# A change to a kernel

A Trainium2 kernel in raw Bass. Each change is traced through the code before it is run; then its result is given, and at the end why.

## The inputs

From the reference program:

~~~python
kernel_name = 'mk_adj_ffn_d2_adj_r2_9bbc05'
~~~

The reference program's inputs, by name, type and shape:

~~~text
x: float32 [4096, 128]
adj: float32 [4096, 4096]
L0_gnn_W: float32 [128, 128]
L0_ffn_W_fx: float32 [512, 128]
L0_ffn_b_fx: float32 [512]
L0_ffn_W_x: float32 [512, 128]
L0_ffn_b_x: float32 [512]
L0_ffn_W_slice: float32 [64, 64]
L0_ffn_b_slice: float32 [64]
L0_ffn_temperature: float32 [1, 8, 1, 1]
L0_ffn_hy_in_w: float32 [1168, 512]
L0_ffn_hy_conv_w: float32 [640, 3]
L0_ffn_hy_conv_b: float32 [640]
L0_ffn_hy_dt_bias: float32 [8]
L0_ffn_hy_A_log: float32 [8]
L0_ffn_hy_D: float32 [8]
L0_ffn_hy_fcD_w: float32 [8, 512]
L0_ffn_hy_norm_w: float32 [512]
L0_ffn_hy_out_w: float32 [512, 512]
L0_ffn_out_w: float32 [128, 512]
L0_ffn_out_b: float32 [128]
L1_gnn_h0: float32 [4096, 128]
L1_gnn_a: float32 [256, 1]
L1_gnn_temp: float32 [5]
L1_ffn_route_id: int32 [64]
L1_ffn_Wi: float32 [256, 128]
L1_ffn_bi: float32 [256]
L1_ffn_Wr: float32 [2, 16, 256, 256]
L1_ffn_br: float32 [2, 16, 256]
L1_ffn_Ws: float32 [2, 1, 256, 256]
L1_ffn_bs: float32 [2, 1, 256]
L1_ffn_Wo: float32 [128, 256]
L1_ffn_bo: float32 [128]
~~~

## The kernel

This version passes the check below. Parts that the changes do not touch are left out, as marked.

~~~python
from contextlib import ExitStack
import numpy as np
import concourse.bass as bass
from concourse import mybir
F32 = mybir.dt.float32
BF16 = mybir.dt.bfloat16
U8 = mybir.dt.uint8
F8 = mybir.dt.float8e4
I32 = mybir.dt.int32
ALU = mybir.AluOpType
ACT = mybir.ActivationFunctionType
AX = mybir.AxisListType
RMAX = bass.bass_isa.ReduceOp.max
P = 128
N = 4096
F = 128
NT = N // P
BANK = 512
NB = N // BANK
HALF = N // 2
EPS = 1e-5
H = 8
G = 64
HG = H * G
DI = 512
# ... lines 26 to 29 left out
HID = 256
# ... lines 31 to 34 left out
MARK = 64.0
MARK_F8 = 2.0
class Chain:
    def __init__(self, eng, sem):
        self.eng, self.sem, self.n, self.turn, self.start = eng, sem, 0, 0, 0
# ... lines 40 to 48 left out
class Core:
    def __init__(self, nc, args, out):
        self.nc, self.args, self.out, self.chain = nc, args, out, None
    def stage(self, name):
        return Stage(self, name)
    def own(self, dve):
        self.chain = self.chain or Chain(dve, self.ctx.enter_context(self.nc.semaphore("dve_own")))
        return self.chain
class Stage:
    def __init__(self, core, name):
        self.core, self.nc, self.name, self.ctx = core, core.nc, name, ExitStack()
# ... lines 60 to 63 left out
    def sb(self, name, shape, dt=F32):
        return self.ctx.enter_context(self.nc.sbuf_tensor(f"{self.name}_{name}", shape, dt))
    def ps(self, name, shape, dt=F32):
        return self.ctx.enter_context(self.nc.psum_tensor(f"{self.name}_{name}", shape, dt))
    def sem(self, name):
        return self.core.ctx.enter_context(self.nc.semaphore(f"{self.name}_{name}"))
# ... lines 70 to 79 left out
def token_statistics(nc, dve, own, stats, mean, var_eps, x=None):
    if x is not None:
        with dve.Fori(0, NT // 4) as i:
            own.enter(i, 1)
            for b in range(4):
                t = 4 * i + b
                last = nc.vector.bn_stats(stats[:, bass.ds(t, 1), :], x[:, bass.ds(t, 1), :])
            own(last)
            own.leave(NT // 4)
    mean_e, m2_e, mean_o, m2_o = (stats[:, :, k] for k in (1, 2, 4, 5))
    own(nc.vector.tensor_tensor(mean[:, :], mean_e, mean_o, ALU.add))
    nc.vector.tensor_tensor(mean_o, mean_e, mean_o, ALU.subtract)
    own(nc.vector.tensor_tensor(m2_e, m2_e, m2_o, ALU.add))
    nc.vector.tensor_scalar(mean[:, :], mean[:, :], 0.5, None, ALU.mult)
    own(nc.vector.scalar_tensor_tensor(out=m2_o, in0=mean_o, scalar=F / 4, in1=mean_o, op0=ALU.mult, op1=ALU.mult))
    own(nc.vector.tensor_tensor(m2_e, m2_e, m2_o, ALU.add))
    own(nc.vector.tensor_scalar(var_eps[:, :], m2_e, 1.0 / F, EPS, ALU.mult, ALU.add))
def constants(core, pool, made):
    nc = core.nc
    nc.gpsimd.memset(core.ident[:, :], 0.0).then_inc(made, 1)
    pool.wait_ge(made, 1)
    nc.gpsimd.affine_select(out=core.ident[:, :], in_=core.ident[:, :], compare_op=ALU.not_equal,
                            fill=1.0, base=0, pattern=[[-1, P]], channel_multiplier=1).then_inc(made, 1)
    pool.wait_ge(made, 2)
def split3(nc, own, parts, src, rest):
    own(nc.vector.tensor_copy(parts[0], src))
    own(nc.vector.tensor_tensor(rest, src, parts[0], ALU.subtract))
    own(nc.vector.tensor_copy(parts[1], rest))
# ... lines 108 to 116 stand in the diff
            at += n
            return words[0:rows, at - n:at]
        self.w_x = take(G, H * F).rearrange("p (h f) -> p h f", h=H)
        self.w_sliceT = take(G, G)
        self.b_xT = take(G, H)
        self.first = take(G, H)
        self.b_slice = take(1, G)
        self.temp = take(P, H)
        self.r_temp = take(P, H)
        self.loaded = st.sem("slice_loaded")
        self.prepared = st.sem("slice_prepared")
        self.multiplied = st.sem("slice_multiplied")
        self.read = st.sem("slice_read")
    def load(self, sp):
        a = self.core.args
        for dst, src in ((self.w_x, a["L0_ffn_W_x"].rearrange("(h p) f -> p h f", p=G)), (self.w_sliceT, a["L0_ffn_W_sliceT"]),
                         (self.b_xT, a["L0_ffn_b_xT"]), (self.b_slice, a["L0_ffn_b_slice"].unsqueeze(0)),
                         (self.temp, a["L0_ffn_temperature"].partition_broadcast(P))):
            sp.dma_start(dst, src).then_inc(self.loaded, 16)
    def prepare(self, dve, own):
        nc = self.core.nc
        dve.wait_ge(self.loaded, 16 * 5)
        own(nc.vector.tensor_copy(self.first, self.w_x[:, :, 0]))
        own(nc.vector.tensor_tensor(self.w_x, self.w_x, bcast_mid(self.first, F), ALU.subtract))
        nc.vector.tensor_copy(self.w_x[:, :, 0], self.b_xT).then_inc(self.prepared, 1)
        own(nc.vector.tensor_scalar(self.temp, self.temp, 1e-6, None, ALU.max))
        own(nc.vector.reciprocal(self.r_temp, self.temp))
    def multiply(self, pe):
# ... lines 145 to 156 stand in the diff
        own(nc.vector.tensor_tensor(wc[0:1], wc[0:1], bcast_mid(self.r_temp[0:1, :], G), ALU.mult))
# ... lines 158 to 192 stand in the diff
    below = st.sb("below", [P, NT])
    mean = st.sb("mean", [P, NT])
    var_eps = st.sb("var_eps", [P, NT])
# ... lines 196 to 204 stand in the diff
    total_ready = st.sem("total_ready")
# ... lines 206 to 214 stand in the diff
    projected = st.sem("projected")
    scaled = st.sem("scaled")
    added = st.sem("added")
    evac = rows[:, 0, 0:2 * BANK].rearrange("p (b n) -> p b n", b=2)
    act_out = rows[:, 1, 0:2 * BANK].rearrange("p (b n) -> p b n", b=2)
# ... lines 220 to 225 stand in the diff
            constants(core, pool, made)
# ... lines 227 to 259 stand in the diff
                nc.scalar.activation(root[:, t:t + 1], var_eps[:, t:t + 1], ACT.Sqrt,
                                     scale=core.rowsum[:, t:t + 1]).then_inc(root_ready, 1)
            def evacuate(k):
                act.wait_ge(bank_done, k + 1)
                nc.scalar.activation(evac[:, k % 2, :], core.acc[:, k, :], ACT.Copy).then_inc(evacuated, 1)
            def scale_bank(k):
                act.wait_ge(projected, k + 1)
                if k >= 2:
                    act.wait_ge(added, k - 1)
                for q in range(GROUP):
                    t = GROUP * k + q
                    ins = nc.scalar.activation(act_out[:, k % 2, q * P:(q + 1) * P], core.acc[:, k, q * P:(q + 1) * P], ACT.Relu, scale=d[:, t:t + 1])
                ins.then_inc(scaled, 1)
            nc.scalar.activation(d_root[:, :], core.rowsum[:, :], ACT.Sqrt).then_inc(root_ready, 1)
            for k in range(2):
                evacuate(k)
            act.wait_ge(total_ready, NT + 1)
            for k in range(NB):
                scale_bank(k)
                if k + 2 < NB:
                    evacuate(k + 2)
        @block.vector
# ... lines 282 to 288 stand in the diff
                    ins = nc.vector.tensor_copy(below[32 * b:32 * b + 32, GROUP * s:GROUP * s + GROUP],
# ... lines 290 to 302 stand in the diff
                dve.sem_inc(total_ready, 1)
                dve.wait_ge(root_ready, t + 1)
                own(nc.vector.reciprocal(scale[:, t:t + 1], root[:, t:t + 1]))
                if t >= 2:
                    dve.wait_ge(cols_used, 2 * (t - 2) + 2)
# ... lines 308 to 337 stand in the diff
            def end_bank(k):
                dve.wait_ge(scaled, k + 1)
                nc.vector.tensor_tensor(xg[:, k, :], xg[:, k, :], act_out[:, k % 2, :], ALU.add).then_inc(added, 1)
                dve.wait_ge(added, k + 1)
                for q in range(GROUP):
                    nc.vector.bn_stats(core.stats[:, GROUP * k + q, :], core.x[:, GROUP * k + q, :])
            for k in range(NB):
                end_bank(k)
        @block.tensor
        def _(pe):
            acc = core.acc
            slices.multiply(pe)
            def project(k):
                pe.wait_ge(evacuated, k + 1)
# ... lines 352 to 381 stand in the diff
                if k == AHEAD:
                    pe.wait_ge(w_ready, 1)
                if k > AHEAD:
                    project(k - AHEAD - 1)
Q = 4
def slice_gather(core, st):
    nc = core.nc
    mean = st.sb("mean", [P, NT])
    var_eps = st.sb("var_eps", [P, NT])
    root = st.sb("root", [P, NT])
# ... lines 392 to 397 left out
    total = st.sb("total", [P, 2, 2 * H])
# ... lines 399 to 423 left out
    def steps(eng, step, own=None, per=0):
# ... lines 425 to 435 left out
    with st.block() as block:
        @block.sync
        def _(sp):
            for b in range(2):
                sp.sem_inc(sw_stored[b], 16)
                sp.sem_inc(swT_stored[b], 16)
            sp.dma_start(core.x_kept, core.x[:, :, :]).then_inc(x_stored, 16)
            core.mixer_weights.load(sp, core.args)
# ... lines 444 to 458 left out
        def _(act):
# ... lines 460 to 481 left out
            nc.scalar.activation(root[:, :], var_eps[:, :], ACT.Sqrt).then_inc(rooted, 1)
# ... lines 483 to 485 left out
        def _(dve):
            own = core.own(dve)
            def normalise(u, m):
                dve.wait_ge(gathered_pair, u + 1)
                for q in range(2):
                    t = 2 * u + q
                    ins = nc.vector.tensor_scalar(xn[:, m, q, 1:F], column(core.x, t)[:, 1:F], mean[:, bass.ds(t, 1)],
# ... lines 493 to 498 left out
            def divide(u, b):
                dve.wait_ge(exped, u + 3)
                own(nc.vector.tensor_reduce(total[:, b, :], heads(e[:, b, :]), AX.X, ALU.add))
                own(nc.vector.reciprocal(inv[:, b, :], total[:, b, :]))
# ... lines 503 to 512 left out
            dve.sem_inc(sw_ready, 2)
            token_statistics(nc, dve, own, core.stats, mean, var_eps)
            dve.sem_inc(rooted, 1)
# ... lines 516 to 525 left out
        def _(pe):
# ... lines 527 to 531 left out
            def products(u, b):
# ... lines 533 to 547 left out
            def step(k, m, inside=False):
                if inside or k < pairs:
                    products(k, m % 2)
# ... lines 551 to 554 left out
            pe.sem_inc(gathered_pair, 4)
            pe.sem_inc(exped, 2)
            pe.sem_inc(swT_ready, 1)
# ... lines 558 to 562 left out
class MixerWeights:
    LOADS = 12
    def __init__(self, st):
        self.in_wT = st.sb("in_wT", [P, 4, NPROJ])
        self.w_fxT = st.sb("w_fxT", [P, DI])
        self.w_fx0 = st.sb("w_fx0", [P, DI])
        self.conv_w = st.sb("conv_w", [P, CH, 3])
        self.conv_b = st.sb("conv_b", [P, CH])
        self.dt_bias = st.sb("dt_bias", [P, H])
        self.a_pos = st.sb("a_pos", [P, H])
        self.d_skip = st.sb("d_skip", [G, H])
        self.fcdT = st.sb("fcdT", [P, 4, H])
        self.norm_w = st.sb("norm_w", [P, 4])
        self.out_wT = st.sb("out_wT", [P, 4, F])
        self.out_b8 = st.sb("out_b8", [P, F])
        self.loaded = st.sem("mixer_loaded")
        self.row_taken = st.sem("mixer_row_taken")
        self.bias_in = st.sem("mixer_bias_in")
    def load(self, sp, a):
        loads = ((self.w_fxT[:, :], a["L0_ffn_W_fxT"]), (self.w_fx0[:, :], a["L0_ffn_W_fxT"][0, :].partition_broadcast(P)),
                 (self.in_wT[:, :, :], a["L0_ffn_hy_in_wT"].rearrange("(k p) n -> p k n", p=P)),
                 (self.conv_w[:, :, :], a["conv_w"]), (self.conv_b[:, :], a["conv_b"]),
                 (self.dt_bias[:, :], a["L0_ffn_hy_dt_bias"].partition_broadcast(P)),
                 (self.a_pos[:, :], a["L0_ffn_hy_A_log"].partition_broadcast(P)),
                 (self.d_skip[:, :], a["L0_ffn_hy_D"].partition_broadcast(G)),
# ... lines 588 to 590 left out
                 (self.out_b8[:, :], a["L0_ffn_out_b"].partition_broadcast(P)))
        assert len(loads) == self.LOADS
        for dst, src in loads:
            sp.dma_start(dst, src).then_inc(self.loaded, 16)
    def prepare(self, core, pool):
        nc = core.nc
        pool.wait_ge(self.loaded, 16 * self.LOADS)
# ... lines 598 to 601 left out
        pool.dma_start(self.w_fxT[0:1, :], core.args["L0_ffn_b_fx"].unsqueeze(0)).then_inc(self.bias_in, 16)
        pool.wait_ge(self.bias_in, 16)
PAIRS = NT // 2
SW_RING = 4
PAIR_ORDER = [PAIRS - 2, PAIRS - 1] + list(range(PAIRS - 2))
# ... lines 607 to 610 left out
STORE_SLOT = {i: slot for i, slot in zip([k for k in range(PAIRS) if k not in STAYING], (0, 1, 2, 3, 0, 1, 2, 3, 1, 2, 3, 1))}
# ... lines 612 to 618 left out
def mixer(core, st):
    nc, a = core.nc, core.args
# ... lines 621 to 626 left out
    words = core.x[:, :, :].rearrange("p t f -> p (t f)")
    at = 0
    def take(n, rows=P):
        nonlocal at
        at += n
        return words[0:rows, at - n:at]
# ... lines 633 to 645 left out
    xc = words[:, xpad_at:xpad_at + CH * G].rearrange("p (c t) -> p c t", c=CH)
    c_pad = st.sb("c_pad", [G, G + 2])
    after = st.sb("after", [P, G])
# ... lines 649 to 660 left out
    ps = [st.ps(f"ps{k}", [P, BANK]) for k in range(6)]
# ... lines 662 to 675 left out
    with st.block() as block:
        @block.sync
        def _(sp):
# ... lines 679 to 684 left out
            sp.dma_start(core.coef[:, :], a["L1_gnn_temp"].partition_broadcast(P)).then_inc(core.coef_in, 16)
# ... lines 686 to 794 left out
        def _(act):
            done = 0
            def keep_turned(tiles):
                nonlocal done
                for n in range(done, done + tiles):
                    if n in STAYING:
                        g, c = divmod(PAIR_ORDER[n], 2)
                        kept = core.first_swT[:, 1 - g, 2 * c + 1, :, :].rearrange("p k n -> p (k n)")
                    else:
                        kept = swT[STORE_SLOT[n]]
# ... lines 805 to 807 left out
                    nc.scalar.activation(kept, turn_ps[:, n % 2, :], ACT.Copy).then_inc(swT_ready, 1)
# ... lines 809 to 831 left out
        def _(pe):
            mm, tr = nc.tensor.matmul, nc.tensor.transpose
            done = 0
            def turn(tiles):
                nonlocal done
                for n in range(done, done + tiles):
# ... lines 838 to 840 left out
                    for k in range(4):
                        last = tr(turn_ps[:, n % 2, k * P:(k + 1) * P], slots[n % SW_RING][:, k * P:(k + 1) * P], core.ident[:, :])
                    last.then_inc(turned, 1)
                done += tiles
            for k in range(4):
                last = tr(ps[0][:, k * P:(k + 1) * P], core.scaled[:, k, :], core.ident[:, :])
            last.then_inc(by_tensor, 1)
            turn(TURNS[0])
            pe.wait_ge(by_vector, GT_READY)
            for k in range(4):
                last = mm(ps[2][:, k * P:(k + 1) * P], w_fxT[:, k * P:(k + 1) * P], gT[:, k, :], start=True, stop=True)
            last.then_inc(by_tensor, 1)
# ... lines 853 to 855 left out
            for d in range(2):
                for k in range(4):
                    last = mm(ps[1][d * G:(d + 1) * G, 0:H], stT[:, k, :], in_wT[:, k, base + d * H:base + (d + 1) * H], start=k == 0, stop=k == 3)
            last.then_inc(by_tensor, 1)
            for c in (4, 0, 1, 2, 3):
                lo = DI + c * P
                for k in range(4):
                    last = mm(ps[4][:, c * G:(c + 1) * G], in_wT[:, k, lo:lo + P], stT[:, k, :], start=k == 0, stop=k == 3)
            last.then_inc(by_tensor, 1)
            turn(TURNS[2])
            for k in range(4):
                last = mm(ps[3][0:G, :], stT[:, k, :], in_wT[:, k, 0:DI], start=k == 0, stop=k == 3)
            last.then_inc(by_tensor, 1)
# ... lines 869 to 877 left out
            for d in range(2):
                for k in range(4):
                    last = mm(ps[5][d * G:(d + 1) * G, k * P:(k + 1) * P], xc[:, k, :], core.ident[:, :], start=True, stop=True)
            last.then_inc(by_tensor, 1)
            turn(TURNS[5])
            pe.wait_ge(by_vector, MIX_READY)
            for h in range(H):
                last = mm(ps[2][0:G, h * G:(h + 1) * G], decay[:, h, :], xdt[:, h * G:(h + 1) * G], start=True, stop=True)
            last.then_inc(by_tensor, 1)
            turn(TURNS[6])
            pe.wait_ge(by_vector, Y_READY)
            for k in range(4):
                last = tr(ps[4][:, k * G:(k + 1) * G], y[:, k * P:(k + 1) * P], core.ident[0:G, 0:G])
            last.then_inc(by_tensor, 1)
# ... lines 892 to 894 left out
            for m in range(4):
                for k in range(4):
                    last = mm(ps[0][:, m * G:(m + 1) * G], hy_outT[:, k, m * P:(m + 1) * P], ygT[:, k, :], start=k == 0, stop=k == 3)
            last.then_inc(by_tensor, 1)
            turn(TURNS[8])
            pe.wait_ge(by_vector, OTT_READY)
            for k in range(4):
                for s in range(2):
                    part = slice(s * G, (s + 1) * G)
                    last = mm(ps[3][part, k * F:(k + 1) * F], otT[part, k, :], out_wT[part, k, :], start=True, stop=True)
            last.then_inc(by_tensor, 1)
# ... lines 906 to 908 left out
        core.scaled = st.sb("scaled", [P, 4, F])
        core.sw = st.sb("sw", [P, 2, 2 * HG])
        core.coef_in = core.late.sem("coef_in")
        core.first_in = [core.late.sem(f"first_in{g}") for g in range(2)]
        core.x_back = [core.late.sem(f"x_back{k}") for k in range(2)]
        core.mixer_weights = MixerWeights(st)
# ... lines 915 to 918 left out
def scatter_and_factors(core, st):
    nc, a = core.nc, core.args
# ... lines 921 to 929 left out
    diag = st.sb("diag", [P, 2, BANK])
# ... lines 931 to 935 left out
    rows_ps = st.ps("rows_ps", [P, 2, BANK])
# ... lines 937 to 955 left out
    with st.block() as block:
        @block.sync
        def _(sp):
            sp.dma_start(a_rows[:, :, :].rearrange("p k f -> p (k f)"), a["L1_gnn_a"].partition_broadcast(P)).then_inc(a_in, 16)
            for g in range(2, NB):
# ... lines 961 to 968 left out
        def _(pool):
            for g in range(NB):
# ... lines 971 to 977 left out
        def _(act):
# ... lines 979 to 996 left out
            def copy_rows(g):
                act.wait_ge(rows_done, g + 1)
                act.wait_ge(scattered, 2)
                nc.scalar.activation(core.r_rows[:, g * BANK:(g + 1) * BANK], rows_ps[:, g % 2, :], ACT.Copy).then_inc(rows_copied, 1)
            act.wait_ge(core.coef_in, 16)
            for k in range(NB + 1):
# ... lines 1003 to 1008 left out
                if k < NB:
                    roots(k)
            nc.scalar.activation(core.coef[:, :], core.coef[:, :], ACT.Exp, scale=-1.0).then_inc(exped, 1)
            diagonals(NB - 1)
            act.wait_ge(expo_ready, 1)
            nc.scalar.activation(expo[:, 0:3, :], expo[:, 0:3, :], ACT.Exp).then_inc(exped, 1)
            for c in range(2):
                part = core.r_rows[:, c * N // 4:(c + 1) * N // 4]
                act.wait_ge(rows_raised, c + 1)
                nc.scalar.activation(part, part, ACT.Exp, scale=SLOPE - 1.0).then_inc(exped, 1)
            for g in range(NB - 2, NB):
                copy_rows(g)
            act.wait_ge(exped, 4)
            act.wait_ge(rows_copied, NB)
        @block.vector
        def _(dve):
            own = core.own(dve)
            def add(g):
# ... lines 1027 to 1031 left out
                for t in range(4 * g, 4 * g + 4):
                    ins = nc.vector.bn_stats(core.stats[:, t, :], core.x[:, t, :])
                own(ins)
                for t in range(4 * g, 4 * g + 4):
                    ins = nc.vector.bn_aggr(mv[:, t, :], core.stats[:, t, :])
# ... lines 1037 to 1043 left out
            def products(g):
# ... lines 1045 to 1054 left out
            for k in range(NB + 1):
                if k >= 1:
                    invert(k - 1)
                if k < NB:
                    add(k)
                if k >= 1:
                    products(k - 1)
            dve.wait_ge(by_vector, 2 * NB)
            own(nc.vector.tensor_reduce(top[:, :], feats[:, 1, :], AX.X, ALU.max))
            dve.sem_inc(top_ready, 1)
# ... lines 1065 to 1069 left out
            dve.sem_inc(expo_ready, 1)
            dve.wait_ge(rows_copied, NB // 2)
            for c in range(2):
                part = core.r_rows[:, c * N // 4:(c + 1) * N // 4]
# ... lines 1074 to 1080 left out
            nc.vector.tensor_scalar(core.token[:, :, MARK_HIGH], high, MARK, None, ALU.mult)
            dve.wait_ge(normed, NB)
# ... lines 1083 to 1088 left out
        def _(pe):
            def scatter(g):
# ... lines 1091 to 1095 left out
                for q in range(4):
                    for k in range(4):
                        part = core.first_swT[:, 1 - g, q, k, :] if g < 2 else swT[:, g % 2, q // 2, q % 2, k, :]
                        last = nc.tensor.matmul(out_ps[:, g % 2, q, :], part, core.way_back[:, k, :],
                                                start=k == 0, stop=k == 3)
                last.then_inc(scattered, 1)
            def products(g):
# ... lines 1103 to 1107 left out
            for k in range(NB + 3):
                if k < NB:
                    scatter(k)
                if k >= 3:
                    products(k - 3)
HIGH, LOW, NEG_HIGH, MARK_HIGH = range(4)
RING = 3
# ... lines 1115 to 1117 left out
ACC_BANKS = (((0, 1, 2, 3), (6, 7, 0, 1)), ((4, 5, 6, 7), (0, 1, 2, 3)))
SUM_BANKS = ((4, 5), (2, 3))
# ... lines 1120 to 1127 left out
def turn_sums(core, kept, half):
    for q in range(8):
        ins = core.nc.tensor.transpose(core.psum[:, SUM_BANKS[half][q // 4], (q % 4) * P:(q % 4 + 1) * P],
                                       kept[:, q * P:(q + 1) * P], core.ident[:, :])
    return ins
def add_sums(core, half):
    nc = core.nc
    lo = SUM_BANKS[half][0]
    for k in range(2):
        v = core.psum[:, lo:lo + 2, :].rearrange("p c (u g w) -> p c u g w", u=4, g=4)[:, :, :, 2 * k:2 * k + 2, :]
# ... lines 1138 to 1142 left out
def attention_passes(core, st):
    nc, a = core.nc, core.args
    z = st.sb("z", [P, RING, HALF])
    lower = st.sb("lower", [P, LOWER_RING * HALF], U8)
    sums_kept = lower[:, 0:2 * HALF].bitcast(F32)
    old = lower[:, 0:2 * HALF].bitcast(F32).rearrange("p (b k f) -> p b k f", b=4, k=2)
    acc_kept = st.sb("acc_kept", [P, HALF])
# ... lines 1150 to 1176 left out
    parts = st.sb("parts", [P, 3, 2, NT], BF16)
# ... lines 1178 to 1182 left out
    second_rows = core.r_rows[:, HALF:N]
# ... lines 1184 to 1186 left out
    with st.block() as block:
        @block.sync
        def _(sp):
# ... lines 1190 to 1193 left out
            for t in range(done_tiles):
# ... lines 1195 to 1197 left out
                if t >= 12:
                    sp.wait_ge(z_ready, LAST_HALF + OLD_TILES + 8)
                    g = t - 12
                    rows = slice((done_tiles + 4 * g) * P, (done_tiles + 4 * g + 4) * P)
                    sp.dma_start(core.old_x[:, g, :, :], natural(core.x_dram[rows, :])).then_inc(core.old_in[g], 16)
                    sp.dma_start(core.old_h[:, g, :, :], natural(a["L1_gnn_h0"][rows, :])).then_inc(core.old_in[g], 16)
# ... lines 1204 to 1228 left out
        def _(act):
            def keep_sums_of(p, half, chunks):
                for k in chunks:
                    nc.scalar.activation(acc_kept[:, k * BANK:(k + 1) * BANK], core.psum[:, ACC_BANKS[p][half][k], :],
# ... lines 1233 to 1237 left out
            for n in range(UNITS):
# ... lines 1239 to 1263 left out
                if n == 0:
                    for k in range(4):
                        piece = slice(k * BANK, (k + 1) * BANK)
# ... lines 1267 to 1289 left out
        def _(dve):
            own = core.own(dve)
            inv, rowsum = core.inv_z, core.half_u2
            def weigh(n):
# ... lines 1294 to 1296 left out
                nc.vector.scalar_tensor_tensor(out=zn, in0=zn, scalar=core.token[:, j, HIGH:HIGH + 1],
                                               in1=core.mask[:, j, half * HALF:(half + 1) * HALF], op0=ALU.add, op1=ALU.mult).then_inc(z_ready, 1)
            def compare(n):
# ... lines 1300 to 1304 left out
                nc.vector.tensor_scalar(lower[:, at:at + HALF], z[:, n % RING, :], core.token[:, j, MARK_HIGH:MARK_HIGH + 1], MARK,
                                        ALU.is_gt, ALU.mult).then_inc(lower_ready, 1)
            def keep_sums(half):
                lo = SUM_BANKS[half][0]
                dve.wait_ge(sums_used, NT * (half + 1))
                nc.vector.tensor_copy(sums_kept, core.psum[:, lo:lo + 2, :].rearrange("p c n -> p (c n)")).then_inc(sums_copied, 1)
            def take_sums(half):
# ... lines 1312 to 1314 left out
                dve.sem_inc(sums_added, 1)
                own(nc.vector.tensor_tensor(squares[:, tiles], core.two[:, 1, tiles], core.r[:, tiles], ALU.mult))
                own(nc.vector.tensor_tensor(squares[:, tiles], squares[:, tiles], core.two[:, 0, tiles], ALU.add))
            def make_features(u, part):
                tiles = slice(8 * u, 8 * u + 8)
                v = core.psum[:, FEATURE_BANKS[u]:FEATURE_BANKS[u] + 2, :].rearrange("p c (q f) -> p (c q) f", q=4)
                if part == 0:
# ... lines 1322 to 1329 left out
                    dve.sem_inc(share_ready, 1)
# ... lines 1331 to 1333 left out
                if part in (2, 3):
                    lo = 4 * (part - 2)
                    dve.wait_ge(x_scaled, 8 * u + lo + 4)
# ... lines 1337 to 1343 left out
                    if part == 3:
                        dve.sem_inc(unit_read, 1)
                    own(nc.vector.tensor_scalar(clamped, core.x[:, some, :], THRESH, -THRESH, ALU.min, ALU.max))
                    own(nc.vector.tensor_tensor(core.x[:, some, :], core.x[:, some, :], clamped, ALU.subtract))
                    if part == 3:
                        dve.sem_inc(features_ready, 1)
# ... lines 1350 to 1359 left out
            def weigh_first():
                for k in range(4):
                    piece = slice(k * BANK, (k + 1) * BANK)
                    dve.wait_ge(above_first, k + 1)
                    nc.vector.scalar_tensor_tensor(out=z[:, 0, piece], in0=z[:, 0, piece], scalar=core.token[:, 0, HIGH:HIGH + 1],
                                                   in1=core.mask[:, 0, piece], op0=ALU.add, op1=ALU.mult).then_inc(z_ready if k == 3 else z_first, 1)
# ... lines 1366 to 1376 left out
            for n in range(UNITS):
# ... lines 1378 to 1399 left out
                if n in finish_at:
# ... lines 1401 to 1406 left out
                    dve.sem_inc(old_used, 1)
# ... lines 1408 to 1411 left out
                    nc.vector.bn_aggr(core.mv[:, t, :], core.stats[:, t, :]).then_inc(counted, 1)
# ... lines 1413 to 1434 left out
                if n == BIAS_COPY:
                    dve.wait_ge(core.bias_done, 1)
                    nc.vector.tensor_copy(core.bias.rearrange("p l k g -> p (l k g)"), core.psum[:, 4, 0:4 * N // TOK]).then_inc(core.bias_ready, 1)
# ... lines 1438 to 1440 left out
        def _(pe):
            def sums(n):
                p, half, j = where(n)
                pe.wait_ge(lower_ready, n + 1)
                for k in range(4):
                    lo = k * BANK
                    for m, byte in enumerate((core.mask[:, j, half * HALF + lo:half * HALF + lo + BANK],
# ... lines 1448 to 1450 left out
                        last = nc.tensor.matmul(core.psum[at:at + w.shape[1], SUM_BANKS[half][k // 2], :], w, byte.bitcast(F8),
                                                start=False, stop=j == NT - 1)
                last.then_inc(sums_used, 1)
# ... lines 1454 to 1466 left out
            for n in range(UNITS):
# ... lines 1468 to 1472 left out
                for k in range(4):
# ... lines 1474 to 1484 left out
                    last = nc.tensor.matmul(core.psum[:, ACC_BANKS[p][half][k], :], core.x[:, j, :], z[:, n % RING, k * BANK:(k + 1) * BANK],
                                            start=j == 0, stop=j == NT - 1)
                last.then_inc(z_used, 1)
# ... lines 1488 to 1533 left out
        core.weigh = st.sb("weigh", [P, NT, 9], BF16)
        core.token = st.sb("token", [P, NT, 4])
        core.x0 = st.sb("x0", [P, NT])
        core.two = st.sb("two", [P, 2, NT])
        core.r = st.sb("r", [P, NT])
        core.top_all = st.sb("top_all", [P, 1])
# ... lines 1540 to 1548 left out
        core.route = late.sb("route", [1, N // TOK], I32)
        core.k0 = late.sb("k0", [P, 2])
        core.gamma = late.sb("gamma", [P, NT])
        core.eps = late.sb("eps", [P, 1])
        core.mv = late.sb("mv", [P, NT, 2])
        core.root = late.sb("root", [P, NT])
        core.rstd = late.sb("rstd", [P, NT])
        core.small_in = late.sem("small_in")
        core.counted = late.sem("counted")
        core.rooted = late.sem("rooted")
        core.weights_in = [late.sem(f"weights_in{l}") for l in range(2)]
        core.weights_added = late.sem("weights_added")
        core.old_in = [late.sem(f"old_in{g}") for g in range(4)]
        core.expert_no = late.sb("expert_no", [NE, 1])
        core.normed = late.sem("normed")
        core.x_turned = late.sem("x_turned")
        core.xnT_ready = late.sem("xnT_ready")
        core.first_done = late.sem("first_done")
        core.h0_ready = late.sem("h0_ready")
        core.numbered = late.sem("numbered")
        core.chosen_ready = late.sem("chosen_ready")
        core.bias_done = late.sem("bias_done")
        core.bias_ready = late.sem("bias_ready")
        core.picked_in = [late.sem(f"picked_in{k}") for k in range(PICK_RING)]
# ... lines 1573 to 1589 left out
def expert_weights(core):
    words = core.mask[:, :, :].rearrange("p t n -> p (t n)").bitcast(F32).rearrange("p (t h w) -> p t h w", h=2, w=BANK)
    core.w_routed = [words[:, l * NE:(l + 1) * NE, 0, :] for l in range(2)]
    core.w_both = words[:, :, 0, :].rearrange("p (l e) w -> p l e w", l=2)
    spare = words[:, :, 1, :]
    core.w_shared = spare[:, 0:2, :]
    core.w_in = spare[:, 2, 0:HID]
    core.w_out = spare[:, 2, HID:HID + KH * F].rearrange("p (k f) -> p k f", k=KH)
    core.b_rows = spare[:, 3, :]
    core.routes = spare[:, 4, 0:N // TOK]
    core.b_in = spare[:, 4, N // TOK:N // TOK + KH]
    core.b_out = spare[:, 4, F:2 * F]
    core.bias = spare[:, 4, 2 * F:4 * F].rearrange("p (l k g) -> p l k g", l=2, k=KH)
    core.chosen = spare[0:NE + 1, 4, 2 * F:2 * F + N // TOK]
    core.h0_first = spare[:, HIDDEN_TILES:HIDDEN_TILES + KH, :]
    core.xn_first = spare[:, FRONT_TILES, :].rearrange("p (q f) -> p q f", q=U)
    core.xnT_first = spare[:, FRONT_TILES + 1, :]
    core.xn_second = spare[:, FRONT_TILES + 2, :].rearrange("p (q f) -> p q f", q=U)
    core.picked_first = [spare[:, lo:lo + 4, :].rearrange("p (s l) w -> p s l w", s=2) for lo in (FRONT_TILES + 4, SECOND_TILES)]
    core.acc_turned = spare[:, SECOND_TILES + 4:SECOND_TILES + 8, :]
    core.old_x = spare[:, OLD_TILES:OLD_TILES + 4, :].rearrange("p g (q f) -> p g q f", q=U)
    core.old_h = spare[:, OLD_TILES + 4:OLD_TILES + 8, :].rearrange("p g (q f) -> p g q f", q=U)
# ... lines 1612 to 1621 left out
def routed_mlp(core, st):
    nc = core.nc
    RING = PICK_RING
# ... lines 1625 to 1631 left out
    rows = st.sb("rows", [P, 2, HID])
# ... lines 1633 to 1653 left out
    with st.block() as block:
# ... lines 1655 to 1710 left out
        def _(dve):
# ... lines 1712 to 1724 left out
            def copy_rows(t, l):
# ... lines 1726 to 1728 left out
                nc.vector.tensor_copy(rows[:, l, :], layer_ps[:, l, 0:HID]).then_inc(rows_ready[l], 1)
# ... lines 1730 to 1843 left out
def program(nc, args, out, upto=99):
    core = Core(nc, args, out)
    core.ctx = ExitStack()
    with core.ctx, core.stage("keep") as keep:
        core.ident = keep.sb("ident", [P, P])
        core.zeros_b = keep.sb("zeros_b", [P, BANK], BF16)
        core.x = keep.sb("x", [P, NT, F])
        core.wc = keep.sb("wc", [P, HG])
        core.way_back = core.wc[:, :].rearrange("p (k f) -> p k f", k=4)
        core.sw_dram = nc.dram_tensor("sw_scratch", (NT // 2, P, HG), F32, kind="Internal").ap()
        core.swT_dram = nc.dram_tensor("swT_scratch", (NT, P, HG), F32, kind="Internal").ap()
        core.x_kept = nc.dram_tensor("x_kept", (P, NT, F), F32, kind="Internal").ap()
        core.x_dram = nc.dram_tensor("x_scratch", (N, F), F32, kind="Internal").ap()
        core.rowsum = keep.sb("rowsum", [P, NT])
        core.coef = keep.sb("coef", [P, 5])
        core.coef_rest = keep.sb("coef_rest", [P, 5])
        core.inv_z = keep.sb("inv_z", [P, NT])
        core.half_u2 = keep.sb("half_u2", [P, NT])
        core.mu = keep.sb("mu", [P, NT])
        core.stats = keep.sb("stats", [P, NT, 6])
        with core.stage("masked") as masked:
            core.mask = masked.sb("mask", [P, NT, N], U8)
            with core.stage("gcn") as st:
                core.acc = st.ps("acc", [P, NB, BANK])
# ... lines 1868 to 1931 left out
def kernel(**inputs):
# ... lines 1933 to 1936 left out
    arrays, args = {}, {}
    for name, a in layouts(inputs).items():
        a = np.ascontiguousarray(a)
        arrays[f"in_{name}"] = a
        args[name] = nc.dram_tensor(f"in_{name}", a.shape, _mybir.dt.from_np(a.dtype), kind="ExternalInput").ap()
# ... lines 1942 to 1945 left out
~~~

## The check

Each version is built for the chip and then run in the instruction-level simulator with its race detector on. The run must end, and the outputs must be finite and agree with the reference within bounds. A version can fail by a data race, a semaphore race, a deadlock, NaN or inf, wrong values, a read of memory that it has not written, or a refusal by the build. The simulator fills memory that was never written with NaN and refuses most reads of bytes that still belong to an earlier tile.

## Change 1, to the kernel above

~~~diff
--- before.py
+++ after.py
@@ -108,9 +108,8 @@
     own(nc.vector.tensor_tensor(rest, rest, parts[1], ALU.subtract))
     own(nc.vector.tensor_copy(parts[2], rest))
 class SliceWeights:
-    def __init__(self, core, st):
+    def __init__(self, core, st, words):
         self.core = core
-        words = core.mask[:, NT - 4:NT, :].rearrange("p t n -> p (t n)").bitcast(F32)
         at = 0
         def take(rows, n):
             nonlocal at
@@ -145,12 +144,12 @@
         nc, acc = self.core.nc, self.core.acc
         pe.wait_ge(self.prepared, 1)
         for h in range(H):
-            last = nc.tensor.matmul(acc[:, 0, h * G:(h + 1) * G], self.w_x[:, h, :], self.w_sliceT, start=True, stop=True)
+            last = nc.tensor.matmul(acc[:, NB - 1, h * G:(h + 1) * G], self.w_x[:, h, :], self.w_sliceT, start=True, stop=True)
         last.then_inc(self.multiplied, 1)
     def read_products(self, dve, own):
         core, nc, acc = self.core, self.core.nc, self.core.acc
         wc = core.wc[:, :].rearrange("p (h g) -> p h g", h=H)
-        products = acc[:, 0, :].rearrange("p (h g) -> p h g", h=H)
+        products = acc[:, NB - 1, :].rearrange("p (h g) -> p h g", h=H)
         dve.wait_ge(self.multiplied, 1)
         own(nc.vector.tensor_tensor(wc, products, bcast_mid(self.r_temp, G), ALU.mult))
         own(nc.vector.tensor_tensor(wc[0:1], products[0:1], bcast_row(self.b_slice, H), ALU.add))
@@ -158,35 +157,52 @@
         dve.sem_inc(self.read, 1)
 GROUP = BANK // P
 PIECE = 1856
+PIECES = ((1, 5), (5, 8))
+REST = N - BANK
 def natural_start(t):
     s = t // GROUP
-    return s * BANK - P if s else 0
+    return s * BANK - P
 def row_pieces(t):
+    if t < GROUP:
+        return []
     lo = natural_start(t)
     n = -(-(N - lo) // PIECE)
     step = -(-(N - lo) // (16 * n)) * 16
     return [(a, min(a + step, N)) for a in range(lo, N, step)]
 FIRST_PIECE = [sum(len(row_pieces(u)) for u in range(t)) for t in range(NT + 1)]
+def piece_order(t):
+    s = t // GROUP + 1
+    of_s = 0 if s < PIECES[1][0] else 1
+    if t % GROUP == GROUP - 2 and t < NT - 2:
+        return (of_s, 1 - of_s)
+    if t % GROUP == GROUP - 1 and t < NT - 1:
+        return (1 - of_s, of_s)
+    return (0, 1)
 def bank_order(t):
-    order = list(range(NB))
+    s = t // GROUP + 1
+    parts = [list(range(*PIECES[p])) for p in piece_order(t)]
     if t % GROUP == GROUP - 2 and t < NT - 2:
-        s = t // GROUP + 1
-        order.sort(key=lambda c: (c // 4 != s // 4, c != s, c))
+        parts[0].sort(key=lambda c: (c != s, c))
+        return parts[0] + [0] + parts[1]
     if t % GROUP == GROUP - 1 and t < NT - 1:
-        s = t // GROUP + 1
-        order.sort(key=lambda c: (c // 4 == s // 4, c == s, c))
-    return order
+        parts[1].sort(key=lambda c: (c == s, c))
+    return [0] + parts[0] + parts[1]
 TAIL = 2
 AHEAD = 2
 def gcn_propagate(core, st):
     nc = core.nc
     adj_rows = core.args["adj"].rearrange("(t p) c -> t p c", p=P)
-    adj_cols = core.args["adjT"].rearrange("(t p) (h c) -> t h p c", p=P, h=2)
+    adj_cols = core.args["adjT"].rearrange("(t p) c -> t p c", p=P)
+    first_cols = core.args["adjT"].rearrange("(t p) c -> p t c", p=P)
     x_parts = natural(core.args["x"])
     SLOTS = 3
     rows = st.sb("rows", [P, SLOTS, PIECE])
-    cols = st.sb("cols", [P, 4, HALF])
-    slices = SliceWeights(core, st)
+    cols = st.sb("cols", [P, 2, REST])
+    kept_last = st.sb("kept_last", [P, BANK])
+    ones_row = st.sb("ones_row", [P, P])
+    row_words = rows[:, :, :].rearrange("p k c -> p (k c)")
+    slices = SliceWeights(core, st, row_words[:, 0:PIECE])
+    sums = row_words[:, PIECE:PIECE + 2 * BANK].rearrange("p (k c) -> p k c", k=2)
     made = st.sem("made")
     x_in = [st.sem(f"x_in{k}") for k in range(4)]
     part_sum = st.sb("part_sum", [P, NT, 3])
@@ -196,9 +212,14 @@
     root = st.sb("root", [P, NT])
     scale = st.sb("scale", [P, NT])
     y = st.sb("y", [P, 2, F])
-    strip = core.mask[0:32, NT - 5, 0:4 * BANK].bitcast(F32)
+    strip = core.mask[0:32, NT - 5, 4 * BANK:8 * BANK].bitcast(F32)
     rows_in = [st.sem(f"rows_in{k}") for k in range(SLOTS)]
     cols_in = [st.sem(f"cols_in{k}") for k in range(4)]
+    w_in = st.sem("w_in")
+    strip_read = st.sem("strip_read")
+    kept_in = x_in[1:4] + rows_in + [w_in, slices.loaded]
+    KEPT_LAST = 16 * (5 + 2)
+    kept_summed = strip_read
     rows_summed = st.sem("rows_summed")
     cols_masked = st.sem("cols_masked")
     cols_used = st.sem("cols_used")
@@ -206,9 +227,7 @@
     root_ready = st.sem("root_ready")
     y_ready = st.sem("y_ready")
     strip_done = st.sem("strip_done")
-    strip_read = st.sem("strip_read")
     w_ready = core.w_ready
-    w_in = st.sem("w_in")
     whole = NT - TAIL
     bank_done = st.sem("bank_done")
     evacuated = st.sem("evacuated")
@@ -220,6 +239,12 @@
     d_root = st.sb("d_root", [P, NT])
     d = st.sb("d", [P, NT])
     xg = core.x[:, :, :].rearrange("p (g q) f -> p g (q f)", q=GROUP)
+    def kept(t):
+        return core.mask[:, t + 1, 0:4 * BANK].bitcast(F32) if t < NT - 1 else kept_last[:, :]
+    def kept_pair(t):
+        return core.mask[:, t + 1:t + 3, 0:4 * BANK].bitcast(F32)
+    def columns_of(t, c):
+        return cols[:, t % 2, (c - 1) * BANK:c * BANK] if c else kept(t)
     with st.block() as block:
         @block.gpsimd
         def _(pool):
@@ -227,33 +252,49 @@
         @block.sync
         def _(sp):
             slices.load(sp)
-            for k in range(4):
+            def load_x(k):
                 sp.dma_start(core.x[:, 8 * k:8 * k + 8, :], x_parts[:, 8 * k:8 * k + 8, :]).then_inc(x_in[k], 16)
             def load_rows(t):
                 for k, (lo, hi) in enumerate(row_pieces(t)):
                     n = FIRST_PIECE[t] + k
+                    if n == 0:
+                        sp.wait_ge(strip_done, 1)
+                        sp.wait_ge(slices.read, 1)
                     if n >= SLOTS:
                         sp.wait_ge(rows_summed, n - SLOTS + 1)
                     sp.dma_start(rows[:, n % SLOTS, 0:hi - lo], adj_rows[t][:, lo:hi]).then_inc(rows_in[n % SLOTS], 16)
             def load_cols(t):
-                for k in range(2):
+                for k, piece in enumerate(piece_order(t)):
                     if t >= 2:
-                        sp.wait_ge(cols_masked, 2 * (t - 2) + k + 1)
-                        sp.wait_ge(cols_used, 2 * (t - 2) + k + 1)
-                    sp.dma_start(cols[:, 2 * (t % 2) + k, :], adj_cols[t, bank_order(t)[4 * k] // 4]).then_inc(cols_in[2 * (t % 2) + k], 16)
-            load_rows(0)
-            sp.dma_start(core.gcn_w[:, :], core.args["L0_gnn_W"]).then_inc(w_in, 16)
-            sp.dma_start(core.gcn_w0[:, :], core.args["L0_gnn_W"][0, :].partition_broadcast(P)).then_inc(w_in, 16)
+                        used = 2 * (t - 2) + piece_order(t - 2).index(piece) + 1
+                        sp.wait_ge(cols_masked, used)
+                        sp.wait_ge(cols_used, used)
+                    lo, hi = (c * BANK for c in PIECES[piece])
+                    sp.dma_start(cols[:, t % 2, lo - BANK:hi - BANK], adj_cols[t][:, lo:hi]).then_inc(cols_in[2 * (t % 2) + k], 16)
+            load_x(0)
+            for g in range(NT // GROUP):
+                t = GROUP * g
+                n = GROUP if t + GROUP < NT else GROUP - 1
+                if n < GROUP:
+                    sp.wait_ge(slices.prepared, 1)
+                sp.dma_start(core.mask[:, t + 1:t + 1 + n, 0:4 * BANK].bitcast(F32), first_cols[:, t:t + n, 0:BANK]).then_inc(kept_in[g], 16)
+            sp.dma_start(kept_last[:, :], first_cols[:, NT - 1, 0:BANK]).then_inc(kept_in[NT // GROUP - 1], 16)
             for t in range(NT):
                 if t + 1 < NT:
                     load_rows(t + 1)
                 load_cols(t)
+                if t == 2:
+                    sp.dma_start(core.gcn_w[:, :], core.args["L0_gnn_W"]).then_inc(w_in, 16)
+                    sp.dma_start(core.gcn_w0[:, :], core.args["L0_gnn_W"][0, :].partition_broadcast(P)).then_inc(w_in, 16)
+                if t == GROUP - 1:
+                    for k in range(1, 4):
+                        load_x(k)
         @block.scalar
         def _(act):
             for t in range(NT):
                 for k, (lo, hi) in enumerate(row_pieces(t)):
                     n = FIRST_PIECE[t] + k
-                    act.wait_ge(rows_in[n % SLOTS], 16 * (n // SLOTS + 1))
+                    act.wait_ge(rows_in[n % SLOTS], 16 * (n // SLOTS + 2))
                     nc.scalar.activation(rows[:, n % SLOTS, 0:hi - lo], rows[:, n % SLOTS, 0:hi - lo], ACT.Copy,
                                          accum_out=part_sum[:, t, k:k + 1]).then_inc(rows_summed, 1)
                 act.wait_ge(total_ready, t + 1)
@@ -282,7 +323,7 @@
         def _(dve):
             own = core.own(dve)
             def read_strip(s):
-                dve.wait_ge(strip_done, s)
+                dve.wait_ge(strip_done, s + 1)
                 own(nc.vector.transpose(strip, core.acc[0:32, s, :]))
                 dve.sem_inc(strip_read, 1)
                 for b in range(4):
@@ -290,13 +331,16 @@
                                                 strip.rearrange("p (q b c) -> p q b c", q=GROUP, b=4)[:, :, b, 0])
                 own(ins)
             def scaled_tokens(t):
-                dve.wait_ge(rows_summed, FIRST_PIECE[t + 1])
                 s, n = t // GROUP, len(row_pieces(t))
-                if t % GROUP == 0 and s:
+                if s:
+                    dve.wait_ge(rows_summed, FIRST_PIECE[t + 1])
+                if t % GROUP == 0:
                     read_strip(s)
-                parts = [part_sum[:, t, k:k + 1] for k in range(n)] + ([below[:, t:t + 1]] if s else [])
+                parts = [part_sum[:, t, k:k + 1] for k in range(n)] + [below[:, t:t + 1]]
                 total = core.rowsum[:, t:t + 1]
-                if len(parts) == 3:
+                if len(parts) == 1:
+                    own(nc.vector.tensor_copy(total, parts[0]))
+                elif len(parts) == 3:
                     own(nc.vector.scalar_tensor_tensor(out=total, in0=parts[0], scalar=parts[1], in1=parts[2], op0=ALU.add, op1=ALU.add))
                 else:
                     own(nc.vector.tensor_tensor(total, parts[0], parts[1], ALU.add))
@@ -308,30 +352,53 @@
                 nc.vector.tensor_scalar(y[:, t % 2, 1:F], core.x[:, t, 1:F], mean[:, t:t + 1], scale[:, t:t + 1],
                                         ALU.subtract, ALU.mult).then_inc(y_ready, 1)
             def keep_mask(t):
-                for k in range(2):
-                    h = bank_order(t)[4 * k] // 4
+                if t == NT - 1:
+                    dve.wait_ge(bank_done, 1)
+                elif t:
+                    dve.wait_ge(cols_used, 2 * t)
+                if t:
+                    dve.wait_ge(cols_masked, 2 * t)
+                nc.vector.tensor_scalar(core.mask[:, t, 0:BANK], kept(t), 0.0, MARK, ALU.is_gt, ALU.mult)
+                for k, piece in enumerate(piece_order(t)):
+                    lo, hi = (c * BANK for c in PIECES[piece])
                     dve.wait_ge(cols_in[2 * (t % 2) + k], 16 * (t // 2 + 1))
-                    nc.vector.tensor_scalar(core.mask[:, t, h * HALF:(h + 1) * HALF], cols[:, 2 * (t % 2) + k, :],
+                    nc.vector.tensor_scalar(core.mask[:, t, lo:hi], cols[:, t % 2, lo - BANK:hi - BANK],
                                             0.0, MARK, ALU.is_gt, ALU.mult).then_inc(cols_masked, 1)
             nc.vector.memset(core.zeros_b[:, :], 0.0)
             nc.vector.memset(y[:, :, 0:1], 1.0)
+            own(nc.vector.memset(ones_row[:, :], 0.0))
+            nc.vector.memset(ones_row[:, 0:1], 1.0).then_inc(kept_summed, 1)
             slices.prepare(dve, own)
-            for k in range(4):
-                dve.wait_ge(x_in[k], 16)
+            def count_tokens(k):
+                dve.wait_ge(x_in[k], 32 if k else 16)
                 for t in range(8 * k, 8 * k + 8):
                     ins = nc.vector.bn_stats(core.stats[:, t, :], core.x[:, t, :])
-                if k == 0:
-                    slices.read_products(dve, own)
-            own(ins)
-            token_statistics(nc, dve, own, core.stats, mean, var_eps)
+                return ins
+            def statistics_of(lo, hi):
+                token_statistics(nc, dve, own, core.stats[:, lo:hi, :], mean[:, lo:hi], var_eps[:, lo:hi])
+            own(count_tokens(0))
+            slices.read_products(dve, own)
+            statistics_of(0, 8)
+            for g in range(2):
+                dve.wait_ge(kept_in[g], 16)
+            own(nc.vector.tensor_tensor(sums, kept_pair(2), kept_pair(GROUP + 2), ALU.add))
+            for g in range(2, NT // GROUP - 1):
+                dve.wait_ge(kept_in[g], 16)
+                own(nc.vector.tensor_tensor(sums, sums, kept_pair(GROUP * g + 2), ALU.add))
+            dve.sem_inc(kept_summed, 1)
+            dve.wait_ge(kept_in[NT // GROUP - 1], KEPT_LAST)
             scaled_tokens(0)
             for t in range(NT):
                 if t + 1 < NT:
                     scaled_tokens(t + 1)
-                if t == 2:
-                    dve.wait_ge(w_in, 32)
+                if t == GROUP:
+                    dve.wait_ge(w_in, 48)
                     nc.vector.tensor_tensor(core.gcn_w[:, :], core.gcn_w[:, :], core.gcn_w0[:, :], ALU.subtract).then_inc(w_ready, 1)
                 keep_mask(t)
+                if GROUP <= t < GROUP + 3:
+                    own(count_tokens(t - GROUP + 1))
+                if t == GROUP + 2:
+                    statistics_of(8, NT)
                 if t == NT - 2:
                     dve.wait_ge(root_ready, NT + 1)
                     nc.vector.reciprocal(d[:, :], d_root[:, :]).then_inc(total_ready, 1)
@@ -352,30 +419,48 @@
                 for q in range(GROUP):
                     last = nc.tensor.matmul(acc[:, k, q * P:(q + 1) * P], evac[:, k % 2, q * P:(q + 1) * P], core.gcn_w[:, :], start=True, stop=True)
                 last.then_inc(projected, 1)
+            def sum_columns(columns, start, stop):
+                return nc.tensor.matmul(acc[:, 0, :], ones_row[:, :], columns, start=start, stop=stop)
+            pe.wait_ge(kept_summed, 1)
+            for g in range(NT // GROUP - 1):
+                pe.wait_ge(kept_in[g], 16)
+                for t in (GROUP * g, GROUP * g + 1):
+                    sum_columns(kept(t), t == 0, False)
+            pe.wait_ge(kept_summed, 2)
+            for k in range(2):
+                sum_columns(sums[:, k, :], False, False)
+            pe.wait_ge(kept_in[NT // GROUP - 1], KEPT_LAST)
+            for t in range(NT - GROUP, NT):
+                last = sum_columns(kept(t), False, t == NT - 1)
+            last.then_inc(strip_done, 1)
             pe.wait_ge(slices.read, 1)
             for t in range(whole):
+                s = t // GROUP + 1
                 pe.wait_ge(y_ready, t + 1)
-                for k, c in enumerate(bank_order(t)):
-                    if k % 4 == 0:
-                        pe.wait_ge(cols_in[2 * (t % 2) + k // 4], 16 * (t // 2 + 1))
-                    s = t // GROUP + 1
+                for c in bank_order(t):
+                    for k, piece in enumerate(piece_order(t)):
+                        if c in range(*PIECES[piece]):
+                            pe.wait_ge(cols_in[2 * (t % 2) + k], 16 * (t // 2 + 1))
+                    if t == 0 and c == 0:
+                        pe.wait_ge(strip_read, 3)
                     if t % GROUP == GROUP - 1 and c == s:
-                        pe.wait_ge(strip_read, s)
-                    last = nc.tensor.matmul(acc[:, c, :], y[:, t % 2, :], cols[:, 2 * (t % 2) + k // 4, (c % 4) * BANK:(c % 4 + 1) * BANK],
-                                            start=t == 0, stop=t % GROUP == GROUP - 2 and c == s,
+                        pe.wait_ge(strip_read, s + 3)
+                    ends_strip = t % GROUP == GROUP - 2 and c == s
+                    last = nc.tensor.matmul(acc[:, c, :], y[:, t % 2, :], columns_of(t, c), start=t == 0 and c > 0, stop=ends_strip,
                                             skip_group_check=GROUP * c - 2 < t)
-                    if t % GROUP == GROUP - 2 and c == s:
+                    if ends_strip:
                         last.then_inc(strip_done, 1)
-                    if k % 4 == 3:
+                    if c in [[b for b in bank_order(t) if b in range(*PIECES[p])][-1] for p in range(2)]:
                         last.then_inc(cols_used, 1)
             pe.wait_ge(y_ready, NT)
             for k in range(NB + AHEAD + 1):
                 for t, c in ((NT - 2, k), (NT - 1, k - AHEAD)):
                     if not 0 <= c < NB:
                         continue
-                    if c % 4 == 0:
-                        pe.wait_ge(cols_in[2 * (t % 2) + c // 4], 16 * (t // 2 + 1))
-                    last = nc.tensor.matmul(acc[:, c, :], y[:, t % 2, :], cols[:, 2 * (t % 2) + c // 4, (c % 4) * BANK:(c % 4 + 1) * BANK],
+                    for p in range(2):
+                        if c == PIECES[p][0]:
+                            pe.wait_ge(cols_in[2 * (t % 2) + p], 16 * (t // 2 + 1))
+                    last = nc.tensor.matmul(acc[:, c, :], y[:, t % 2, :], columns_of(t, c),
                                             start=False, stop=t == NT - 1, skip_group_check=True)
                     if t == NT - 1:
                         last.then_inc(bank_done, 1)
~~~

### Trace

1. The diff in order.
   - `SliceWeights` takes `words` from `rows` slot 0 instead of `mask` tiles 28..31. Its products move from PSUM bank 0 to bank 7.
   - `PIECES`, `piece_order`, `bank_order`: columns 512..4095 come in two pieces, and bank 0 comes from a kept copy.
   - `row_pieces` is empty for t < 4.
   - Buffers: `cols` [P,2,3584], `kept_last`, `ones_row`, `sums` in `rows` slot 1. `strip` moves to bytes 2048..4095 of mask tile 27.
   - Semaphores: `kept_in` reuses x_in[1..3], rows_in[0..2], w_in and slices.loaded; `kept_summed` is `strip_read`.
   - Sync queue: kept groups ahead of the row and column loads, later x and weight loads. Scalar: row count base +1.
   - Vector: strip 0, kept sums, split statistics, a rewritten `keep_mask`. Tensor: a column-sum group in bank 0, then the main loop.

2. Space. The old `cols` took 4*2048*4 = 32768 bytes. The new set is 28672 + 2048 + 512 = 31232, so the total shrinks. The slice words need 1024+64+8+8+64+8+8 = 1184 of 1856. `sums` occupies words 1856..2879, inside slot 1.

3. Who writes the kept data? Group g = 0 fills mask tiles 1..4 with adjT tiles 0..3, columns 0..511; g = 6 fills 25..28; g = 7 has n = 3 and fills 29..31, and `kept_last` takes tile 31. `kept(t)` is `mask[:, t + 1, 0:4 * BANK]`, so every tile has its bytes. Strip bytes 2048..4095 of tile 27 do not meet kept(26) at 0..2047. Bitcast start offsets are multiples of 4096.

4. Can a shared semaphore satisfy a wait wrongly?
   - slices.loaded: `prepare` waits for 80, and `sp.wait_ge(slices.prepared, 1)` holds the further 32 back. KEPT_LAST = 112 is the full sum.
   - rows_in: row load n = 0 waits `strip_done` 1 and `slices.read` 1. PE's strip_done follows all PE kept waits and `kept_summed` 2, which follows the vector waits for 16. Scalar then waits 16*(n//3+2) = 32 for n = 0, 48 for n = 3.
   - w_in: the two weight loads come after `load_cols(2)`, which waits cols_masked 1 and cols_used 1, both after every wait for 16. Vector waits 48 at t = 4.
   - x_in[1..3]: loaded after `load_cols(3)`; awaited at 32.
   No pair is open at once.

5. `strip_read` counts: the memset of `ones_row[:, 0:1]` gives 1, `dve.sem_inc(kept_summed, 1)` gives 2, and read_strip(s) gives s+3. PE waits 3 for t = 0, c = 0, and s+3 when t % 4 == 3. Could the second increment overtake the memset's? The Trainium skill calls the vector queue strict FIFO, and awaited results of later vector instructions (the multiplied products go through PE and back) lie between. It cannot. `strip_done`: the sums give 1, strip s gives s+1, and the reader waits s+1.

6. Sum coverage. PE adds tiles 4g and 4g+1 for g = 0..6; vector adds kept_pair(2), (6), (10) … (26) into `sums`; PE then adds tiles 28..31. All 32 tiles are covered once. `ones_row` has ones in column 0 only, so row 0 of bank 0 is the total and other rows are zero. Its first matmul has start=True, its last stop=True.

7. Does bank 0 become wrong, as `start=t==0 and c > 0` never clears it? Rows 1..127 hold exact zeros with written bits set, so accumulation is right. Row 0 keeps an extra finite total. Projection multiplies row 0 by row 0 of `gcn_w`, which `gcn_w - gcn_w0` makes zero. The excess vanishes. `skip_group_check` is -2 < t, true for bank 0.

8. Bank 7: the products are read by vector before `slices.read`, and PE waits for it before t = 0 writes bank 7 with start. The sums use bank 0 meanwhile, so no two engines share a bank. Strip 0 is read before y_ready 1 and PE waits strip_read 3.

9. Orders by hand. t = 0: pieces (0,1), banks 0..7. t = 2: s = 1, of_s = 0, banks 1,2,3,4,0,5,6,7. t = 3: pieces (1,0), banks 0,5,6,7,2,3,4,1. t = 18: s = 5, pieces (1,0), banks 5,6,7,0,1,2,3,4. Each tile of the main loop raises cols_used twice, the second at its last bank.

10. `load_cols` finds the same piece's index in t-2. If the order is swapped, the first wait asks for both pieces, so the cols_in entry by k is also finished. With t = 4 against t = 2 both are (0,1); t = 5 against t = 3 is swapped and first waits 2*3+2 = 8. No cols_in wait can mix two tiles.

11. `keep_mask(t)` overwrites tile t, home of kept(t-1). At t = 1 it waits cols_used 2 and cols_masked 2; at t = 30, 60 and 60; at t = 31, bank_done 1 and cols_masked 62. cols_used stops at 60, hence the special case. bank_done 1 comes at tail k = 2 after tile 30's bank 0 at k = 0; the Trainium skill says matmuls complete in program order. Reads of kept(t) lie in tile t+1 or kept_last. Strip's last use is scaled_tokens(28) in iteration 27, before keep_mask(27).

12. Deadlock. scaled_tokens(4) waits rows_summed 2 and strip_done 2. SP issues load_rows(4), two pieces of 1856, before load_cols(3), after load_cols(2), which needs only tile 0. PE raises strip_done 2 at tile 2's first bank. Scalar reaches those rows after total_ready 4, given in iteration 2. In the tail PE needs only y_ready 32 and columns up to bank_done 1; load_cols(31) needs tile 29's counts.

13. Statistics. scaled_tokens 0..7 use x_in[0] and statistics_of(0, 8). Tiles 8..31 are counted at t = 4, 5, 6, finished at t = 6; scaled_tokens(8) runs at t = 7. For t < 4 `parts` is `below` alone and is copied; later counts are 3 or 2.

14. Slot reuse: row piece 0 waits slices.read, piece 1 follows in queue order after strip_done 1, so `w_x` and `sums` are spent. `evac` and `act_out` follow all row sums.

15. No fault emerges. The riskiest access is the mask write over kept(t-1), closed by `dve.wait_ge(cols_used, 2 * t)` and `bank_done`. The storage of `gcn_w` is in lines left out, and the builder's handling of the strided three-dimensional bitcast is not shown. The forecast is a pass.

Verdict before the run: it passes the check (chance of passing: 80 in 100).

### Result

The version passed the check. It also gave the right result on a Trainium2 chip.

## Why change 1 passed

A near version failed with a data race:

~~~text
RaceCondition: Single-core race (core 0)
WRITE(masked_mask) without proper synchronization with prior op READ(masked_mask) which is DVE instruction #292, but this WRITE is only synchronized with DVE instructions through #291.
Prior Instruction I-1216 : DVE TensorScalarPtr wait:S[gcnp_cols_used]>=60 out=[dt.uint8@masked_mask_set+122880:[[131072, 128], [1, 512]]] in=[dt.float32@masked_mask_set+31744:[[32768, 128], [1, 512]], 0, 64] op0=AluOpType.is_gt reverse0=False op1=AluOpType.mult reverse1=False apply_transpose=False is_tensor_scalar_addr=False is_scalar_tensor_tensor=False is_tensor_tensor_scan=False negate_second_output=False 
[cut]
~~~

From that version to this one:

~~~diff
--- before.py
+++ after.py
@@ -357,4 +357,6 @@
                 elif t:
                     dve.wait_ge(cols_used, 2 * t)
+                if t:
+                    dve.wait_ge(cols_masked, 2 * t)
                 nc.vector.tensor_scalar(core.mask[:, t, 0:BANK], kept(t), 0.0, MARK, ALU.is_gt, ALU.mult)
                 for k, piece in enumerate(piece_order(t)):
~~~

The weak place is `core.mask[:, t, 0:BANK]`, whose bytes lie in `kept(t-1)`. After the column sums they have two readers: the tensor engine's matmul for tile t-1, and the vector engine's own comparison in `keep_mask(t-1)`. `cols_used` and `bank_done` order the matmuls, not that comparison. The added `dve.wait_ge(cols_masked, 2 * t)` orders the vector read: the counted piece comparisons follow that read on a queue the Trainium skill calls strict FIFO.

The near version lacks only this wait. Its message names I-1216, a vector write at byte 122880 = 30*4096 and a float32 read at 31744*4 = 126976 = 31*4096: the comparison of tile 30 reading `kept(30)`. The later write is cut off, but the bytes read and the place of the added wait make it very likely the bank-0 write of `keep_mask(31)`, synchronised only through #291. At t = 31 there is no `scaled_tokens(t + 1)`, whose vector operations stand before the earlier `keep_mask` calls and likely order them through `own`, whose body is left out. With the wait, t = 31 needs 62 counts, all from tiles 0 to 30.

The deciding rule comes from the message: a vector write over bytes that an earlier vector instruction reads needs synchronisation with that read. The near version on a chip: not run.

The trace in hindsight. The forecast was right. Step 11 decided it: it placed `kept(t-1)` in tile t and counted 60 at t = 30 and 62 at t = 31 for `cols_masked`, both of which recount correctly. It never named the vector engine's own read as what that wait protects. Step 15 is false where it says the mask write is "closed by `dve.wait_ge(cols_used, 2 * t)` and `bank_done`": the near version has both and still races; `dve.wait_ge(cols_masked, 2 * t)` is also needed. The pass settles step 15's doubt about the builder's strided bitcast. The storage of `gcn_w` rested on left-out lines. Step 3's "Bitcast start offsets are multiples of 4096" holds for the kept copies in `core.mask` but not for `strip`, which starts at 27*4096 + 2048 = 112640; that offset is still a multiple of 4, so nothing fails by it.

To carry over. When a buffer is reused in place and one engine both reads the old bytes and later overwrites them, check that a wait covers that engine's own earlier read as well as the other engine's, especially on the last trip, where intervening work drops out.
